# Stack of alternating GQA and MHA cross-attention layers with residuals

A Trainium2 kernel in raw Bass, and a series of changes to it. Each change is traced through the code, then its result is given.

Four streams of four layers fill 16 slots per trip: even slots hold GQA items (layers 0 and 2), odd slots MHA items (layers 1 and 3), and slot 1 holds a late item of the previous round. PE computes contexts, scores, values and outputs into the PSUM buffers `ring_c`, `so_flat`, `ring_t` and `misc`; DVE takes maxima, shifts, normalises and finishes; ACT does exponentials and high-part copies; Pool makes low parts; SP issues loads, DMA transposes and stores. In slot j the engines work on item j and on neighbours such as c = j + 1, p = j - 1, o = j - 2 and u = j - 3. Semaphores alone order the engines: `at` converts the increments per item in `PER_ITEM` into a running count to wait for. Trip 0 starts at slot -2, and trip NIT drains the last round in slots 0 to `TAIL` - 1 = 4.

## The inputs

The reference program's inputs, by name, type and shape:

~~~text
x: float32 [64, 128, 128]
ctx_2048: float32 [64, 77, 256]
mask_S_fk1: float32 [128]
mask_S_fk0: float32 [128]
L0_xattn_wq: float32 [128, 128]
L0_xattn_wk: float32 [256, 32]
L0_xattn_wv: float32 [256, 32]
L0_xattn_wo: float32 [128, 128]
L0_xattn_norm_w: float32 [128]
L1_xattn_Wq: float32 [128, 1024]
L1_xattn_Wk: float32 [256, 1024]
L1_xattn_Wv: float32 [256, 1024]
L1_xattn_Wo: float32 [1024, 128]
L1_xattn_bo: float32 [128]
L1_xattn_token_indices_A: int32 [2]
L1_xattn_token_indices_B: int32 [2]
L2_xattn_wq: float32 [128, 128]
L2_xattn_wk: float32 [256, 32]
L2_xattn_wv: float32 [256, 32]
L2_xattn_wo: float32 [128, 128]
L2_xattn_norm_w: float32 [128]
L3_xattn_Wq: float32 [128, 1024]
L3_xattn_Wk: float32 [256, 1024]
L3_xattn_Wv: float32 [256, 1024]
L3_xattn_Wo: float32 [1024, 128]
L3_xattn_bo: float32 [128]
L3_xattn_token_indices_A: int32 [2]
L3_xattn_token_indices_B: int32 [2]
~~~

## The kernel

This version passes the check below. Parts that the changes do not touch are left out, as marked.

~~~python
from contextlib import ExitStack
import numpy as np
import concourse.bass as bass
from concourse import mybir
ALU = mybir.AluOpType
ACT = mybir.ActivationFunctionType
AX_X = mybir.AxisListType.X
F32 = mybir.dt.float32
F16 = mybir.dt.float16
BF16 = mybir.dt.bfloat16
I32 = mybir.dt.int32
P = 128
H = 16
EPS = 1e-5
SUPPRESS = 20.0
STREAMS = 4
LAYERS = 4
SLOTS = STREAMS * LAYERS
PLACES = [0, 3, 8, 11]
ITEMS = [next((st, la, int(2 * st + PLACES[la] >= SLOTS)) for st in range(STREAMS) for la in range(LAYERS)
              if (2 * st + PLACES[la]) % SLOTS == j) for j in range(SLOTS)]
HI, LO = 0, 1
def build(nc, x_d, ctx_d, mask_a_d, mask_b_d, gqa_w, mha_w, out_d):
    B, T, D = x_d.shape
    S, C = ctx_d.shape[1:]
    KC = C // P
    GD = D // H
    KVG = gqa_w[0]["wk"].shape[1] // GD
    R = H // KVG
    INNER = mha_w[0]["Wq"].shape[1]
    MD = INNER // H
    NOC = INNER // P
    HPC = P // MD
    HS = H * S
    BANK = 512
    NIT = B // STREAMS
    TAIL = max(j for j in range(SLOTS) if ITEMS[j][2]) + 4
    assert T == P and D == P and GD * R * 4 == P and HS <= 3 * BANK
    W_GQA = 16.0
    W_M = 16.0
    W_V = 64.0
    W_P = 4096.0
    MHA_SCALE = float(MD) ** -0.5 / W_M
    Y_SCALE = 1.0 / (W_V * W_V)
    SS_MUL = GD * W_GQA ** 4 / D
    SS_ADD = GD * W_GQA ** 4 * EPS
    def stream(j):
        return ITEMS[j % SLOTS][0]
    def layer(j):
        return ITEMS[j % SLOTS][1]
    def is_gqa(j):
        return layer(j) % 2 == 0
    def following(j):
        return j + (3 if is_gqa(j) else 5)
    def m_place(h):
        return h % HPC * NOC + h // HPC
    def round_of(it, j):
        return it + j // SLOTS - ITEMS[j % SLOTS][2]
    def exists(it, j):
        return not isinstance(it, int) or 0 <= round_of(it, j) < NIT
    HEADS_G = BANK // S
    G_CHUNKS = [(h, min(H, h + HEADS_G)) for h in range(0, H, HEADS_G)]
    V_CHUNKS = [(n, n + BANK) for n in range(0, INNER, BANK)]
    HEADS_O = 6
    HALF = H // 2
    gqa_only, mha_only = (1, 0, 1, 0), (0, 1, 0, 1)
    dma = (16,) * 4
    first_only, last_only, each, two = (1, 0, 0, 0), (0, 0, 0, 1), (1, 1, 1, 1), (2, 2, 2, 2)
    NG = len(G_CHUNKS)
    n_ctx = (1, NG) * 2
    n_cv = (0, len(V_CHUNKS)) * 2
    n_o = (1, 2, 1, 2)
    mha_dma = (0, 16, 0, 16)
    whole = [h for h in (BANK // S, 2 * BANK // S, H)]
    MAX_STEPS = {True: [(0, H)], False: list(zip([0] + whole[:2], whole))}
    n_s = (1, 3, 1, 3)
    PER_ITEM = {
        "q_raw": gqa_only, "q_hi": gqa_only, "q_lo": gqa_only, "kb": gqa_only,
        "ms": gqa_only, "rstd": gqa_only, "sq": gqa_only, "xb": mha_only,
        "s_raw": n_s, "s_max": n_s, "s_sub": two, "p_exp": two, "p_hi": two, "p_lo": two,
        "ctx_raw": n_ctx, "ctx_hi": n_ctx, "ctx_lo": n_ctx,
        "cv_raw": n_cv, "cv_hi": n_cv, "cv_lo": n_cv,
        "turned_hi0": dma, "turned_hi1": dma, "turned_lo0": dma, "turned_lo1": dma,
        "ot_raw": gqa_only, "ot_hi": gqa_only, "ot_lo": gqa_only,
        "o_hi": mha_only, "o_lo": mha_only, "turned_o_hi": mha_dma, "turned_o_lo": mha_dma,
        "o_raw": n_o, "o_rcp": two, "o_norm": n_o,
        "yg_raw": gqa_only, "ym_raw": mha_only, "xg_f32": gqa_only, "xg_hi": gqa_only, "xg_lo": gqa_only,
        "xm_f32": mha_only, "xm_hi": mha_only, "xm_lo": mha_only,
        "x_in": first_only, "ct_raw": first_only, "ct_hi": first_only, "ct_lo": first_only,
        "xr_raw": last_only, "xr": last_only, "out": last_only,
    }
    def at(name, it, j, k):
        per = [PER_ITEM[name][ITEMS[n][1]] for n in range(SLOTS)]
        late = [PER_ITEM[name][ITEMS[n][1]] * ITEMS[n][2] for n in range(SLOTS)]
        it, j = it + j // SLOTS, j % SLOTS
        if isinstance(it, int) and it <= 0:
            return sum(per[:j]) - sum(late[:j]) + k if it == 0 else 0
        if isinstance(it, int) and it == NIT:
            return it * sum(per) - sum(late) + sum(late[:j]) + k
        return it * sum(per) - sum(late) + sum(per[:j]) + k
    def chunks(j):
        if is_gqa(j):
            return [(j + 1, "ctx", k) for k in range(NG)]
        return [(j + 1, "ctx", 0)] + [(j, "cv", k) for k in range(len(V_CHUNKS))]
    assert NG == 3 and len(V_CHUNKS) == 2
    def bank_of(j, fam, k):
        return k % 2 if fam == "cv" or not is_gqa(j) else 1
# ... lines 108 to 117 left out
    def x_sem(j, part):
        return ("xg_" if is_gqa(j) else "xm_") + part
    with ExitStack() as ctx:
        def sb(name, shape, dt):
            return ctx.enter_context(nc.sbuf_tensor(name, shape, dt))
        def ps(name, shape):
            return ctx.enter_context(nc.psum_tensor(name, shape, F32))
        def sem(name):
            return ctx.enter_context(nc.semaphore(name))
# ... lines 127 to 137 left out
        def in_arena(width, dt):
            words = width if dt == F32 else (width + 1) // 2
            view = arena[:, taken[0]:taken[0] + words]
            taken[0] += words
            assert taken[0] <= ARENA
            return view if dt == F32 else view.bitcast(dt)[:, 0:width]
# ... lines 144 to 209 left out
        V_COL = KVG * S
        X_IN, Y_GQA = slice(0, T), slice(P, 2 * P)
        X_RES = slice(2 * P, 2 * P + D)
        SS_COL = HS + 64
# ... lines 214 to 232 left out
        NB = len(prep_banks)
        NTQ = NOC // 4
        NTK = NOC * KC // 4
        NMM = H * KC // 4
        PREP = NTQ + NTK + NMM
        block = ctx.enter_context(nc.Block())
        @block.sync
        def _(sp):
# ... lines 241 to 273 left out
            def turn(it, j, part, half):
                x = (HI, LO)[part == "lo"]
                name = f"turned_{part}{half}"
                sp.wait_ge(sems["p_" + part], at("p_" + part, it, j, half + 1))
                sp.nop(nofuse=True)
                if part == "hi" and half == 0 and exists(it, j - 2):
                    sp.wait_ge(sems["o_raw"], at("o_raw", it, j - 2, n_o[layer(j - 2)]))
                    sp.nop(nofuse=True)
                if exists(it, j - 1):
                    sp.wait_ge(sems[name], at(name, it, j - 1, 16))
                    sp.nop(nofuse=True)
                hs = slice(half * HALF, (half + 1) * HALF)
                sp.dma_start(p_t[j % 2][:, x, hs, :], p_s[j % 2][:, x, hs, :].rearrange("p h s -> p (h s)"), transpose=True).then_inc(sems[name], 16)
            def turn_out(it, j):
                for x, part in ((HI, "hi"), (LO, "lo")):
                    sp.wait_ge(sems["o_" + part], at("o_" + part, it, j, 1))
                    sp.nop(nofuse=True)
                    if exists(it, j - 2):
                        sp.wait_ge(sems["ym_raw"], at("ym_raw", it, j - 2, 1))
                        sp.nop(nofuse=True)
                        sp.wait_ge(sems["turned_o_" + part], at("turned_o_" + part, it, j - 2, 16))
                        sp.nop(nofuse=True)
                    sp.dma_start(o_t[:, x, :, :], o_s[:, x, :], transpose=True).then_inc(sems["turned_o_" + part], 16)
            def slot(it, j):
                e, o, u = j + 2, j - 2, j - 3
                more = layer(e) == 0 and exists(it, e) and exists(it + 1, e)
                st, n = stream(e), round_of(it, e) + 1
                if not is_gqa(j) and exists(it, o):
                    turn_out(it, o)
                if more:
                    sp.wait_ge(sems["x_in"], at("x_in", it, e, 1))
                    sp.dma_start(x_nat[st][:, :], x_d[n * STREAMS + st, :, :]).then_inc(load_x[st], 16)
                    sp.wait_ge(sems["ct_raw"], at("ct_raw", it, e, 1))
                    sp.dma_start(ctx_nat[st][:, :], ctx_d[n * STREAMS + st, :, :]).then_inc(load_c[st], 16)
                if exists(it, j):
                    for part in ("hi", "lo"):
                        for half in range(2):
                            turn(it, j, part, half)
                if layer(u) == LAYERS - 1 and exists(it, u):
                    sp.wait_ge(sems["out"], at("out", it, u, 1))
                    sp.dma_start(out_d[round_of(it, u) * STREAMS + stream(u), :, :], y_out[stream(u)][:, :]).then_inc(stored[stream(u)], 16)
            for j in range(-2, SLOTS):
                slot(0, j)
            with sp.Fori(1, NIT - 2) as it:
                for j in range(SLOTS):
                    slot(it, j)
            for j in range(2 * SLOTS):
                slot(NIT - 2 + j // SLOTS, j % SLOTS)
            for j in range(TAIL):
                slot(NIT, j)
            for st in range(STREAMS):
                sp.wait_ge(stored[st], 16 * (NIT + 1))
        @block.gpsimd
        def _(pool):
# ... lines 328 to 336 left out
            for n in range(2):
                pool.memset(bias_r[n][:, :, :], 0.0).then_inc(consts_pool, 1)
                pool.memset(p_s[n][:, :, :, S:P], 0.0).then_inc(consts_pool, 1)
            pool.memset(log_w[:, :], float(np.log(W_P))).then_inc(consts_pool, 1)
            for n in range(2):
                pool.memset(v_gqa[n][:, :, :, :], 0.0).then_inc(pool_step, 1)
                pool.memset(v_mha[n][:, :, :, :], 0.0).then_inc(pool_step, 1)
            for n in range(STREAMS):
                pool.memset(y_out[n][:, :], 0.0).then_inc(stored[n], 16)
            pool.wait_ge(pool_step, 5)
            for n in range(2):
# ... lines 348 to 363 left out
            def slot(it, j):
                par, p, o, e, u = j % 2, j - 1, j - 2, j + 2, j - 3
                if is_gqa(j) and exists(it, j):
                    r = j // 2 % 2
                    pool.wait_ge(sems["ms"], at("ms", it, j, 1))
                    pool.tensor_tensor(rstd[:, r:r + 1], ms[:, r:r + 1], minus_half[:, :], ALU.pow).then_inc(sems["rstd"], 1)
                if is_gqa(o) and exists(it, o):
                    x_parts(it, following(o))
                if exists(it, j):
                    for k in range(2):
                        hs = slice(k * HALF, (k + 1) * HALF)
                        pool.wait_ge(sems["p_hi"], at("p_hi", it, j, k + 1))
                        pool.tensor_tensor(p_s[par][:, LO, hs, 0:S], probs[:, hs, :], p_s[par][:, HI, hs, 0:S], ALU.subtract).then_inc(sems["p_lo"], 1)
                if is_gqa(j):
                    if exists(it, e) and (layer(e) == 0 or exists(it, u)):
                        x_parts(it, e)
                    if exists(it, p):
                        pool.wait_ge(sems["o_hi"], at("o_hi", it, p, 1))
                        pool.tensor_tensor(o_s[:, LO, :], o_n, o_s[:, HI, :], ALU.subtract).then_inc(sems["o_lo"], 1)
# ... lines 383 to 392 left out
        def _(act):
            def high(out, in_, scale):
                return act.activation(out, in_, ACT.Copy, scale=scale)
            def split_out(n):
                act.wait_ge(load_vo, 32 * (n + 1))
                high(wv_m[n][:, HI], st_wv, W_V).then_inc(split_vo, 1)
                high(wo_m[n][:, HI], st_wo, W_V).then_inc(split_vo, 1)
            def fold_high(n):
                for c in range(NMM):
                    k = n * PREP + NTQ + NTK + c
                    act.wait_ge(prep_raw, k + 1)
                    high(m_w[n][:, HI].rearrange("p h k c -> p (h k c)")[:, c * BANK:(c + 1) * BANK], prep_banks[k % NB], W_M).then_inc(prep_hi, 1)
            split_out(0)
            fold_high(0)
            act.wait_ge(load_small, 16 * SMALL_LOADS)
            act.wait_ge(dve_ready, 1)
            for n in range(2):
                high(wq_r[n][:, HI], st_gq[:, n, :].rearrange("p (g a e) -> p g a e", g=KVG, a=1).to_broadcast([P, KVG, 4, R * GD]), W_GQA).then_inc(split_gqa, 1)
                for kc in range(KC):
                    high(wk_r[n][:, HI, kc], st_gk[:, n, kc, :].rearrange("p (g a e) -> p g a e", g=KVG, a=1).to_broadcast([P, KVG, 4 * R, GD]), W_GQA).then_inc(split_gqa, 1)
                high(wv_g[n][:, HI], st_gv[:, n, :, :], W_V).then_inc(split_gqa, 1)
                high(wo_g[n][:, HI], st_go[:, n, :], W_V).then_inc(split_gqa, 1)
            split_out(1)
            fold_high(1)
            def turn_context(it, j):
                act.wait_ge(sems["ct_raw"], at("ct_raw", it, j, 1))
                high(ctx_t[stream(j)][:, HI], ring_t[:, 1, 0:KC * S].rearrange("p (k s) -> p k s", s=S), 1.0).then_inc(sems["ct_hi"], 1)
            def context_chunk(it, j, fam, k):
                b = bank_of(j, fam, k)
                act.wait_ge(sems[fam + "_raw"], at(fam + "_raw", it, j, k + 1))
                if is_gqa(j):
                    if not (isinstance(it, int) and at("kb", it, j, 0) == 0):
                        act.wait_ge(sems["kb"], at("kb", it, j, 0))
                    high(k_rep[:, :, :], ring_c[:, b, 0:KVG * S].rearrange("p (g s) -> p g s", s=S), 1.0)
                    ins = high(v_gqa[j // 2 % 2][0:S, :, HI, 0:GD], ring_c[0:S, b, V_COL:V_COL + KVG * GD].rearrange("p (g d) -> p g d", d=GD), 1.0)
                elif fam == "ctx":
                    h0, h1 = G_CHUNKS[k]
                    ins = high(g_s[:, HI, h0 * S:h1 * S], ring_c[:, b, 0:(h1 - h0) * S], 1.0)
                else:
                    n0, n1 = V_CHUNKS[k]
                    ins = high(v_mha[j // 2 % 2][0:S, HI, n0 // MD:n1 // MD, 0:MD], ring_c[0:S, b, :].rearrange("p (h d) -> p h d", d=MD), 1.0)
                ins.then_inc(sems[fam + "_hi"], 1)
            def exponential(it, j, k):
                r, hs = j // 2 % 2, slice(k * HALF, (k + 1) * HALF)
                act.wait_ge(sems["s_sub"], at("s_sub", it, j, k + 1))
                act.activation(probs[:, hs, :], shifted[:, hs, :], ACT.Exp, bias=log_w[:, :],
                               scale=rstd[:, r:r + 1] if is_gqa(j) else MHA_SCALE).then_inc(sems["p_exp"], 1)
            def high_part(it, j, k):
                hs = slice(k * HALF, (k + 1) * HALF)
                act.wait_ge(sems["p_exp"], at("p_exp", it, j, k + 1))
                high(p_s[j % 2][:, HI, hs, 0:S], probs[:, hs, :], 1.0).then_inc(sems["p_hi"], 1)
            def exponentials(it, j):
                if is_gqa(j):
                    act.wait_ge(sems["rstd"], at("rstd", it, j, 1))
                if not (isinstance(it, int) and at("p_lo", it, j, 0) == 0):
                    act.wait_ge(sems["p_lo"], at("p_lo", it, j, 0))
                if exists(it, j - 2):
                    for name in ("hi0", "hi1", "lo0", "lo1"):
                        act.wait_ge(sems["turned_" + name], at("turned_" + name, it, j - 2, 16))
                exponential(it, j, 0)
                high_part(it, j, 0)
                exponential(it, j, 1)
            def slot(it, j):
                c, p, e, u = j + 1, j - 1, j + 2, j - 3
                mine = [a for a in chunks(j) if exists(it, a[0])]
                if is_gqa(j):
                    if exists(it, u) and layer(u) == LAYERS - 1:
                        act.wait_ge(sems["xr_raw"], at("xr_raw", it, u, 1))
                        if exists(it, u - 2) and layer(u - 2) == LAYERS - 1:
                            act.wait_ge(sems["out"], at("out", it, u - 2, 1))
                        if layer(e) == 0 and exists(it, e):
                            act.wait_ge(sems["ct_raw"], at("ct_raw", it, e, 1))
                        high(x_res[:, :], ring_t[:, 1, X_RES], 1.0).then_inc(sems["xr"], 1)
                    if layer(e) == 0 and exists(it, e):
                        turn_context(it, e)
                    for a in mine[:2]:
                        context_chunk(it, *a)
                    if exists(it, j):
                        exponentials(it, j)
                    for a in mine[2:]:
                        context_chunk(it, *a)
                    if exists(it, j):
                        high_part(it, j, 1)
                    if exists(it, p):
                        act.wait_ge(sems["o_norm"], at("o_norm", it, p, 2))
                        if exists(it, p - 2):
                            for part in ("hi", "lo"):
                                act.wait_ge(sems["turned_o_" + part], at("turned_o_" + part, it, p - 2, 16))
                        high(o_s[:, HI, :], o_n, 1.0).then_inc(sems["o_hi"], 1)
                    return
                if exists(it, c):
                    context_chunk(it, c, "ctx", 0)
                if exists(it, j):
                    exponentials(it, j)
                if exists(it, c):
                    act.wait_ge(sems["q_raw"], at("q_raw", it, c, 1))
                    high(q_rep[:, :, :], ring_t[:, 1, :].rearrange("p (g t) -> p g t", t=T), 1.0).then_inc(sems["q_hi"], 1)
                if exists(it, j):
                    high_part(it, j, 1)
                if exists(it, j):
                    context_chunk(it, j, "cv", 0)
                if exists(it, p):
                    act.wait_ge(sems["ot_raw"], at("ot_raw", it, p, 1))
                    high(o_tg[:, HI, :], ring_t[:, 0, 0:T], 1.0).then_inc(sems["ot_hi"], 1)
                if exists(it, j):
                    context_chunk(it, j, "cv", 1)
            for j in range(-2, SLOTS):
                slot(0, j)
            with act.Fori(1, NIT - 1) as it:
                for j in range(SLOTS):
                    slot(it, j)
# ... lines 504 to 508 left out
        def _(dve):
            def low(out, in_, scale, hi):
                return dve.scalar_tensor_tensor(out=out, in0=in_, scalar=scale, in1=hi, op0=ALU.mult, op1=ALU.subtract)
            steps = [0]
            def step(ins):
                steps[0] += 1
                ins.then_inc(dve_step, 1)
                dve.wait_ge(dve_step, steps[0])
            def turned_weights(n):
                for c in range(NTQ + NTK):
                    k = n * PREP + c
                    dve.wait_ge(prep_raw, k + 1)
                    dst = (wq_t if c < NTQ else wk_t).rearrange("p a b -> p (a b)")
                    o = (c if c < NTQ else c - NTQ) * BANK
                    dve.tensor_copy(dst[:, o:o + BANK], prep_banks[k % NB]).then_inc(prep_free, 1)
            def fold_low(n):
                for c in range(NMM):
                    k = n * PREP + NTQ + NTK + c
                    dve.wait_ge(prep_hi, n * NMM + c + 1)
                    part = slice(c * BANK, (c + 1) * BANK)
                    low(m_w[n][:, LO].rearrange("p h k c -> p (h k c)")[:, part], prep_banks[k % NB], W_M,
                        m_w[n][:, HI].rearrange("p h k c -> p (h k c)")[:, part]).then_inc(prep_free, 1)
            def split_out(n):
                dve.wait_ge(split_vo, 2 * (n + 1))
                low(wv_m[n][:, LO], st_wv, W_V, wv_m[n][:, HI]).then_inc(vo_free, 1)
                low(wo_m[n][:, LO], st_wo, W_V, wo_m[n][:, HI]).then_inc(vo_free, 1)
# ... lines 535 to 572 left out
            def split_gqa_weights():
                NSPLIT = 3 + KC
# ... lines 575 to 598 left out
            def turn_context(it, j):
                st = stream(j)
                dve.wait_ge(sems["ct_hi"], at("ct_hi", it, j, 1))
                low(ctx_t[st][:, LO], ring_t[:, 1, 0:KC * S].rearrange("p (k s) -> p k s", s=S), 1.0, ctx_t[st][:, HI]).then_inc(sems["ct_lo"], 1)
            def context_chunk(it, j, fam, k):
                b = bank_of(j, fam, k)
                dve.wait_ge(sems[fam + "_hi"], at(fam + "_hi", it, j, k + 1))
                if is_gqa(j):
                    raw = ring_c[:, b, 0:KVG * S].rearrange("p (g s) -> p g s", s=S)
                    v = v_gqa[j // 2 % 2]
                    low(k_rep[32:64], raw[32:64], 1.0, k_rep[32:64])
                    low(k_rep[96:128], raw[96:128], 1.0, k_rep[96:128])
                    ins = low(v[0:S, :, LO, 0:GD], ring_c[0:S, b, V_COL:V_COL + KVG * GD].rearrange("p (g d) -> p g d", d=GD), 1.0, v[0:S, :, HI, 0:GD])
                elif fam == "ctx":
                    h0, h1 = G_CHUNKS[k]
                    ins = low(g_s[:, LO, h0 * S:h1 * S], ring_c[:, b, 0:(h1 - h0) * S], 1.0, g_s[:, HI, h0 * S:h1 * S])
                else:
                    n0, n1 = V_CHUNKS[k]
                    v, hs = v_mha[j // 2 % 2], slice(n0 // MD, n1 // MD)
                    ins = low(v[0:S, LO, hs, 0:MD], ring_c[0:S, b, :].rearrange("p (h d) -> p h d", d=MD), 1.0, v[0:S, HI, hs, 0:MD])
                ins.then_inc(sems[fam + "_lo"], 1)
            def spread_keys(it, j):
                dve.wait_ge(sems["ctx_lo"], at("ctx_lo", it, j, 1))
                for r in range(R):
                    ins = dve.tensor_scalar(k_bd[:, :, r, :], k_rep[:, :, :], head_mask[:, r:r + 1], None, ALU.mult)
                ins.then_inc(sems["kb"], 1)
            def normalise(it, j, k):
                dve.wait_ge(sems["o_raw"], at("o_raw", it, j, k + 1))
                if is_gqa(j):
                    o = so_flat[:, 0:H * 2 * (GD + 1)].rearrange("p (h a d) -> p h a d", a=2, d=GD + 1)
                    r = den_r[:, 0:H].unsqueeze(2)
                    dst, width = o_ng[:, :].rearrange("p (h d) -> p h d", d=GD), [P, H, GD]
                    den = o[:, :, HI, GD:GD + 1]
                    dve.reciprocal(r, den)
                    dve.tensor_copy(dst, o[:, :, LO, 0:GD]).then_inc(sems["o_rcp"], 1)
                    dve.wait_ge(sems["o_rcp"], at("o_rcp", it, j, 1))
                    dve.tensor_tensor(dst, dst, o[:, :, HI, 0:GD], ALU.add).then_inc(sems["o_rcp"], 1)
                    dve.wait_ge(sems["o_rcp"], at("o_rcp", it, j, 2))
                    dve.tensor_tensor(dst, dst, r.to_broadcast(width), ALU.mult).then_inc(sems["o_norm"], 1)
                    return
                else:
                    b0, nb, nh = ((0, 2, HEADS_O), (2, 1, H - 2 * HEADS_O))[k]
                    o = so[:, b0:b0 + nb, 0:nh * (MD + 1)].rearrange("p b (h d) -> p b h d", d=MD + 1)
                    h0 = b0 * HEADS_O
                    r = den_r[:, h0:h0 + nb * nh].rearrange("p (b h a) -> p b h a", h=nh, a=1)
                    dst = o_n[:, h0 * MD:(h0 + nb * nh) * MD].rearrange("p (b h d) -> p b h d", h=nh, d=MD)
                    num, den, width = o[:, :, :, 0:MD], o[:, :, :, MD:MD + 1], [P, nb, nh, MD]
                    if k == 0 and exists(it, j - 2):
                        dve.wait_ge(sems["o_lo"], at("o_lo", it, j - 2, 1))
                dve.reciprocal(r, den).then_inc(sems["o_rcp"], 1)
                dve.wait_ge(sems["o_rcp"], at("o_rcp", it, j, k + 1))
                dve.tensor_tensor(dst, num, r.to_broadcast(width), ALU.mult).then_inc(sems["o_norm"], 1)
            def first_x(it, j):
                dve.wait_ge(sems["x_in"], at("x_in", it, j, 1))
                dve.tensor_copy(x_f[stream(j)][:, :], ring_t[:, 0, X_IN]).then_inc(sems["xg_f32"], 1)
            def finish(it, p):
                st = stream(p)
                if is_gqa(p):
                    dve.wait_ge(sems["yg_raw"], at("yg_raw", it, p, 1))
                else:
                    dve.wait_ge(sems["ym_raw"], at("ym_raw", it, p, 1))
                if layer(p) == LAYERS - 1:
                    dve.wait_ge(sems["xr"], at("xr", it, p, 1))
                    dve.wait_ge(stored[st], 16 * (round_of(it, p) + 1))
                    dve.scalar_tensor_tensor(out=y_out[st][:, :], in0=misc[:, 0:D], scalar=Y_SCALE, in1=x_res[:, :],
                                             op0=ALU.mult, op1=ALU.add).then_inc(sems["out"], 1)
                    return
                y, base = ring_t[:, 0, Y_GQA], x_f[st]
                if not is_gqa(p):
                    dve.wait_ge(sems["xb"], at("xb", it, p, 1))
                    y, base = misc[:, 0:T], x_b[st]
                dve.scalar_tensor_tensor(out=x_f[st][:, :], in0=y, scalar=Y_SCALE, in1=base[:, :],
                                         op0=ALU.mult, op1=ALU.add).then_inc(sems[x_sem(following(p), "f32")], 1)
            def softmax_shift(it, j):
                r = j // 2 % 2
                halves = [slice(k * HALF, (k + 1) * HALF) for k in range(2)]
                steps = MAX_STEPS[is_gqa(j)]
                for k, (h0, h1) in enumerate(steps):
                    dve.wait_ge(sems["s_raw"], at("s_raw", it, j, k + 1))
                    if is_gqa(j):
                        dve.tensor_scalar(ms[:, r:r + 1], so_flat[:, SS_COL:SS_COL + 1], SS_MUL, SS_ADD, ALU.mult, ALU.add).then_inc(sems["ms"], 1)
                    dve.tensor_reduce(row_max[:, h0:h1], s_view[:, h0:h1, :], AX_X, ALU.max).then_inc(sems["s_max"], 1)
                for k, hs in enumerate(halves):
                    last = max(n for n, (h0, h1) in enumerate(steps) if h0 < hs.stop)
                    dve.wait_ge(sems["s_max"], at("s_max", it, j, last + 1))
                    if k == 0 and not (isinstance(it, int) and at("p_exp", it, j, 0) == 0):
                        dve.wait_ge(sems["p_exp"], at("p_exp", it, j, 0))
                    dve.tensor_tensor(shifted[:, hs, :], s_view[:, hs, :], row_max[:, hs].unsqueeze(2).to_broadcast([P, HALF, S]),
                                      ALU.subtract).then_inc(sems["s_sub"], 1)
            def slot(it, j):
                c, p, o, e, u = j + 1, j - 1, j - 2, j + 2, j - 3
                mine = [a for a in chunks(j) if exists(it, a[0])]
                if exists(it, j):
                    softmax_shift(it, j)
                if is_gqa(j):
                    if exists(it, o):
                        finish(it, o)
                    if layer(e) == 0 and exists(it, e):
                        first_x(it, e)
                        turn_context(it, e)
                    for a in mine[:2]:
                        context_chunk(it, *a)
                    if exists(it, p):
                        normalise(it, p, 0)
                        normalise(it, p, 1)
                    for a in mine[2:]:
                        context_chunk(it, *a)
                    if exists(it, u):
                        finish(it, u)
                    return
                if exists(it, c):
                    context_chunk(it, c, "ctx", 0)
                    spread_keys(it, c)
                if exists(it, p):
                    normalise(it, p, 0)
                if exists(it, c):
                    dve.wait_ge(sems["q_hi"], at("q_hi", it, c, 1))
                    low(q_rep[64:128], ring_t[64:128, 1, :].rearrange("p (g t) -> p g t", t=T), 1.0, q_rep[64:128]).then_inc(sems["q_lo"], 1)
                if exists(it, j):
                    context_chunk(it, j, "cv", 0)
                if exists(it, p):
                    dve.wait_ge(sems["ot_hi"], at("ot_hi", it, p, 1))
                    low(o_tg[:, LO, :], ring_t[:, 0, 0:T], 1.0, o_tg[:, HI, :]).then_inc(sems["ot_lo"], 1)
                if exists(it, j):
                    context_chunk(it, j, "cv", 1)
            for j in range(-2, SLOTS):
                slot(0, j)
# ... lines 726 to 733 left out
        def _(pe):
            def split_product(out, terms):
                passes = [(a[x], b[y]) for a, b in terms for x, y in ((HI, HI), (HI, LO), (LO, HI))]
                for n, (a, b) in enumerate(passes):
                    ins = pe.matmul(out, a, b, start=(n == 0), stop=(n == len(passes) - 1))
                return ins
            def hl(f):
                return f(HI), f(LO)
# ... lines 742 to 770 left out
            def turn_context(it, j):
                st = stream(j)
                pe.wait_ge(load_c[st], 16 * (round_of(it, j) + 1))
                for kc in range(KC):
                    ins = pe.transpose(ring_t[:, 1, kc * S:(kc + 1) * S], ctx_nat[st][:, kc * P:(kc + 1) * P], ident[0:S, 0:S])
                ins.then_inc(sems["ct_raw"], 1)
            def turn_x(it, j):
                st = stream(j)
                pe.wait_ge(load_x[st], 16 * (round_of(it, j) + 1))
                pe.transpose(ring_t[:, 0, X_IN], x_nat[st][:, :], ident[:, :]).then_inc(sems["x_in"], 1)
            def context_chunk(it, j, fam, k):
                st, n = stream(j), layer(j) // 2
                b = bank_of(j, fam, k)
                if layer(j) == 0:
                    pe.wait_ge(sems["ct_lo"], at("ct_lo", it, j, 1))
                if last := bank_before(it, j, fam, k):
                    item, prev, i = last
                    pe.wait_ge(sems[prev + "_lo"], at(prev + "_lo", it, item, i + 1))
                ct = ctx_t[st]
                if is_gqa(j):
                    for g in range(KVG):
                        split_product(ring_c[:, b, g * S:(g + 1) * S],
                                      [(hl(lambda i: wk_r[n][:, i, kc, g].rearrange("p a d -> p (a d)")), hl(lambda i: ct[:, i, kc, :]))
                                       for kc in range(KC)])
                    ins = split_product(ring_c[0:S, b, V_COL:V_COL + KVG * GD],
                                        [(hl(lambda i: ct[:, i, kc, :]), hl(lambda i: wv_g[n][:, i, kc, :])) for kc in range(KC)])
                elif fam == "ctx":
                    h0, h1 = G_CHUNKS[k]
                    for h in range(h0, h1):
                        ins = split_product(ring_c[:, b, (h - h0) * S:(h - h0 + 1) * S],
                                            [(hl(lambda i: m_w[n][:, i, m_place(h), kc, :]), hl(lambda i: ct[:, i, kc, :])) for kc in range(KC)])
                else:
                    n0, n1 = V_CHUNKS[k]
                    ins = split_product(ring_c[0:S, b, :],
                                        [(hl(lambda i: ct[:, i, kc, :]), hl(lambda i: wv_m[n][:, i, kc, n0:n1])) for kc in range(KC)])
                ins.then_inc(sems[fam + "_raw"], 1)
            def values(it, j, k):
                if k == 0:
                    if not is_gqa(j):
                        pe.wait_ge(sems["cv_lo"], at("cv_lo", it, j, len(V_CHUNKS)))
                    else:
                        pe.wait_ge(sems["ctx_lo"], at("ctx_lo", it, j, 1))
                for part in ("hi", "lo"):
                    pe.wait_ge(sems[f"turned_{part}{k}"], at(f"turned_{part}{k}", it, j, 16))
                for h in range(k * HALF, (k + 1) * HALF):
                    if is_gqa(j):
                        v, o = v_gqa[j // 2 % 2][:, h // R], h * 2 * (GD + 1)
                        pe.matmul(so_flat[:, o:o + 2 * (GD + 1)], p_t[j % 2][:, HI, h, :], v[:, :, :].rearrange("p a d -> p (a d)"), start=True, stop=False)
                        ins = pe.matmul(so_flat[:, o:o + GD + 1], p_t[j % 2][:, LO, h, :], v[:, HI, :], start=False, stop=True)
                    else:
                        o = (h % HEADS_O) * (MD + 1)
                        out, v = so[:, h // HEADS_O, o:o + MD + 1], hl(lambda i: v_mha[j // 2 % 2][:, i, h, :])
                        ins = split_product(out, [(hl(lambda i: p_t[j % 2][:, i, h, :]), v)])
                    if h == H - 1 or (h == 2 * HEADS_O - 1 and not is_gqa(j)):
                        ins.then_inc(sems["o_raw"], 1)
            def turn_o(it, j):
                pe.wait_ge(sems["o_norm"], at("o_norm", it, j, 1))
                pe.transpose(ring_t[:, 0, 0:T], o_ng[:, :], ident[:, :]).then_inc(sems["ot_raw"], 1)
            def output(it, j):
                n = layer(j) // 2
                if is_gqa(j):
                    pe.wait_ge(sems["ot_lo"], at("ot_lo", it, j, 1))
                    split_product(ring_t[:, 0, Y_GQA], [(hl(lambda i: wo_g[n][:, i, :]), hl(lambda i: o_tg[:, i, :]))]).then_inc(sems["yg_raw"], 1)
                    return
                if exists(it, j - 2):
                    name, item = ("out", j - 2) if layer(j - 2) == LAYERS - 1 else ("xg_f32", following(j - 2))
                    pe.wait_ge(sems[name], at(name, it, item, 1))
                for part in ("hi", "lo"):
                    pe.wait_ge(sems["turned_o_" + part], at("turned_o_" + part, it, j, 16))
                terms = [(hl(lambda i: wo_m[n][:, i, c, :]), hl(lambda i: o_t[:, i, c, :])) for c in range(NOC)]
                if layer(j) == LAYERS - 1:
                    terms = [(b, a) for a, b in terms]
                split_product(misc[:, 0:P], terms).then_inc(sems["ym_raw"], 1)
            def scores(it, j):
                st, n = stream(j), layer(j) // 2
                if exists(it, j - 2):
                    pe.wait_ge(sems["o_norm"], at("o_norm", it, j - 2, n_o[layer(j - 2)]))
                if is_gqa(j):
                    pe.wait_ge(sems["sq"], at("sq", it, j, 1))
                    pe.matmul(so_flat[:, SS_COL:SS_COL + 1], x_sq[st][:, :], ones[:, :], start=True, stop=True)
                    pe.wait_ge(sems["kb"], at("kb", it, j, 1))
                    pe.wait_ge(sems["q_lo"], at("q_lo", it, j, 1))
                    kb = k_bd[:, :, :, :].rearrange("p g r s -> p (g r s)")
                    for g in range(KVG):
                        a = g * R * S
                        while a < (g + 1) * R * S:
                            e = min((g + 1) * R * S, (a // BANK + 1) * BANK)
                            ins = pe.matmul(so_flat[:, a:e], q_rep[:, g, :], kb[:, a:e], start=True, stop=True)
                            a = e
                    ins.then_inc(sems["s_raw"], 1)
                else:
                    pe.wait_ge(sems["xm_lo"], at("xm_lo", it, j, 1))
                    pe.wait_ge(sems["ctx_lo"], at("ctx_lo", it, j, len(G_CHUNKS)))
                    ind = bias_r[n][:, :, :].rearrange("p h s -> p (h s)")
                    for a in range(0, HS, BANK):
                        e = min(HS, a + BANK)
                        pe.matmul(so_flat[:, a:e], bias_l[:, :], ind[:, a:e], start=True, stop=False)
                        for x, y in ((HI, HI), (HI, LO), (LO, HI)):
                            ins = pe.matmul(so_flat[:, a:e], x_s[st][:, x, :], g_s[:, y, a:e], start=False, stop=(x == LO))
                        ins.then_inc(sems["s_raw"], 1)
            def queries(it, j):
                st, n = stream(j), layer(j) // 2
                pe.wait_ge(sems["xg_lo"], at("xg_lo", it, j, 1))
                for g in range(KVG):
                    ins = split_product(ring_t[:, 1, g * T:(g + 1) * T],
                                        [(hl(lambda i: wq_r[n][:, i, g].rearrange("p a d -> p (a d)")), hl(lambda i: x_s[st][:, i, :]))])
                ins.then_inc(sems["q_raw"], 1)
            def slot(it, j):
                c, p, o, e, u = j + 1, j - 1, j - 2, j + 2, j - 3
                mine = [a for a in chunks(j) if exists(it, a[0])]
                if exists(it, j):
                    scores(it, j)
                if is_gqa(j):
                    if exists(it, o):
                        pe.wait_ge(sems["ot_lo"], at("ot_lo", it, o, 1))
                    if exists(it, u) and layer(u) == LAYERS - 1:
                        pe.wait_ge(sems["xb"], at("xb", it, u, 1))
                        if exists(it, u - 2) and layer(u - 2) == LAYERS - 1:
                            pe.wait_ge(sems["xr"], at("xr", it, u - 2, 1))
                        pe.transpose(ring_t[:, 1, X_RES], x_b[stream(u)][:, :], ident[:, :]).then_inc(sems["xr_raw"], 1)
                    if layer(e) == 0 and exists(it, e):
                        turn_x(it, e)
                        turn_context(it, e)
                    for a in mine[:1]:
                        context_chunk(it, *a)
                    if exists(it, o):
                        output(it, o)
                    for a in mine[1:2]:
                        context_chunk(it, *a)
                else:
                    if exists(it, c):
                        context_chunk(it, c, "ctx", 0)
                    if exists(it, j):
                        context_chunk(it, j, "cv", 0)
                if exists(it, p):
                    if exists(it, j):
                        pe.wait_ge(sems["s_sub"], at("s_sub", it, j, 2))
                    values(it, p, 0)
                    values(it, p, 1)
                if is_gqa(j):
                    for a in mine[2:]:
                        context_chunk(it, *a)
                    if exists(it, u):
                        output(it, u)
                    return
                if exists(it, c):
                    if exists(it, j - 4) and layer(j - 4) == LAYERS - 1:
                        pe.wait_ge(sems["xr"], at("xr", it, j - 4, 1))
                    queries(it, c)
                if exists(it, j):
                    context_chunk(it, j, "cv", 1)
                if exists(it, p):
                    turn_o(it, p)
# ... lines 924 to 932 left out
CONSTS = 15
ARENA = 11484
SMALL_LOADS = 20
DVE_STEPS = 52
_GQA = ("wq", "wk", "wv", "wo", "norm_w")
_MHA = {"Wq": "Wq", "Wk": "Wk", "Wv": "Wv", "Wo": "Wo", "bo": "bo",
        "tok_a": "token_indices_A", "tok_b": "token_indices_B"}
def kernel(**inputs):
# ... lines 941 to 946 left out
    def given(name):
        a = _np.ascontiguousarray(inputs[name])
        arrays[f"in_{name}_dram"] = a
        return nc.dram_tensor(f"in_{name}_dram", a.shape, _mybir.dt.from_np(a.dtype), kind="ExternalInput").ap()
# ... lines 951 to 954 left out
    out = nc.dram_tensor("out_0_dram", x.shape, _mybir.dt.float32, kind="ExternalOutput").ap()
# ... lines 956 to 959 left out
~~~

## The check

Each version is built for the chip and then run in the instruction-level simulator with its race detector on. The run must end, and the outputs must be finite and agree with the reference within bounds. A version can fail by a data race (a PSUM bank conflict among them), a semaphore race, a deadlock, NaN or inf, wrong values, a read of memory that it has not written, or a refusal by the build. The simulator fills memory that was never written with NaN and refuses most reads of bytes that still belong to an earlier tile.

## Change 1, to the kernel above

~~~diff
--- before.py
+++ after.py
@@ -863,11 +863,13 @@
                     pe.wait_ge(sems["ctx_lo"], at("ctx_lo", it, j, len(G_CHUNKS)))
                     ind = bias_r[n][:, :, :].rearrange("p h s -> p (h s)")
                     for a in range(0, HS, BANK):
+                        if a == 2 * BANK:
+                            ins.then_inc(sems["s_raw"], 1)
                         e = min(HS, a + BANK)
                         pe.matmul(so_flat[:, a:e], bias_l[:, :], ind[:, a:e], start=True, stop=False)
                         for x, y in ((HI, HI), (HI, LO), (LO, HI)):
                             ins = pe.matmul(so_flat[:, a:e], x_s[st][:, x, :], g_s[:, y, a:e], start=False, stop=(x == LO))
-                        ins.then_inc(sems["s_raw"], 1)
+                    ins.then_inc(sems["s_raw"], 1)
             def queries(it, j):
                 st, n = stream(j), layer(j) // 2
                 pe.wait_ge(sems["xg_lo"], at("xg_lo", it, j, 1))
~~~

The MHA branch of scores now increments s_raw once before the third bank's matmuls and once after the loop, instead of once after each bank. Two things are to be checked: whether the s_raw increments of an MHA item add up to the count that PER_ITEM and softmax_shift expect, and whether each s_raw wait covers every so_flat column its tensor_reduce reads.

`"s_raw": n_s` still counts 1 per GQA item and 3 per MHA item. In trip 0 slot 1 holds the late item and does not exist, so the first MHA item is slot 3, behind two GQA items: `at("s_raw", 0, 3, k + 1)` gives 3, 4 and 5. `NG == 3` bounds S to 65..85, so the MHA loop runs over three banks, and the new lines increment after the second and after the third. The count stops at 1 + 1 + 2 = 4.

As to columns, the wait for 3 now follows banks 0 and 1, while the first `tensor_reduce` reads bank 0 only; the wait for 4 follows all three banks. What is read is covered.

The wait for 5 is never met. DVE stays in `softmax_shift` of slot 3 before any subtraction, so `s_sub` stays at 4. ACT's `exponential` awaits 5, `p_hi` stays at 4, and Pool and SP await 5. PE in slot 3 awaits `s_sub` 6 before `values`, so it never reaches the scores of slot 4, the next source of `s_raw`. The circle is closed.

Verdict: it deadlocks.

Result: the version deadlocked.

~~~text
DeadlockException: Deadlock detected!
simulate(): machine quiescent with 29 timeline(s) still parked — deadlock:
  core 0 I-129: parked on SemWait { wait: SyncWait { sync_type: semaphore, id: 112, ant_name: Some("p_hi"), wait_mode: sem_ge_imm, wait_value: Some(5), wait_reg: None }, receive_overhead_ns: 0 }
  core 0 I-2321: parked on SemWait { wait: SyncWait { sync_type: semaphore, id: 112, ant_name: Some("p_hi"), wait_mode: sem_ge_imm, wait_value: Some(5), wait_reg: None }, receive_overhead_ns: 35 }
  core 0 I-2323: parked on DeviceAcquire { device: Engine { engine: Pool, component: WAIT_STAGE }, role: OTHER, parts: DeviceParts { mask: 65535, mode: 0 } }
  core 0 I-2325: parked on DeviceAcquire { device: Engine { engine: Pool, component: WAIT_STAGE }, role: OTHER, parts: DeviceParts { mask: 65535, mode: 0 } }
[cut]
~~~

## Change 2, to the kernel above

~~~diff
--- before.py
+++ after.py
@@ -77,7 +77,7 @@
     PER_ITEM = {
         "q_raw": gqa_only, "q_hi": gqa_only, "q_lo": gqa_only, "kb": gqa_only,
         "ms": gqa_only, "rstd": gqa_only, "sq": gqa_only, "xb": mha_only,
-        "s_raw": n_s, "s_max": n_s, "s_sub": two, "p_exp": two, "p_hi": two, "p_lo": two,
+        "s_raw": two, "s_max": two, "s_sub": two, "p_exp": two, "p_hi": two, "p_lo": two,
         "ctx_raw": n_ctx, "ctx_hi": n_ctx, "ctx_lo": n_ctx,
         "cv_raw": n_cv, "cv_hi": n_cv, "cv_lo": n_cv,
         "turned_hi0": dma, "turned_hi1": dma, "turned_lo0": dma, "turned_lo1": dma,
@@ -432,26 +432,22 @@
                     n0, n1 = V_CHUNKS[k]
                     ins = high(v_mha[j // 2 % 2][0:S, HI, n0 // MD:n1 // MD, 0:MD], ring_c[0:S, b, :].rearrange("p (h d) -> p h d", d=MD), 1.0)
                 ins.then_inc(sems[fam + "_hi"], 1)
-            def exponential(it, j, k):
-                r, hs = j // 2 % 2, slice(k * HALF, (k + 1) * HALF)
-                act.wait_ge(sems["s_sub"], at("s_sub", it, j, k + 1))
-                act.activation(probs[:, hs, :], shifted[:, hs, :], ACT.Exp, bias=log_w[:, :],
-                               scale=rstd[:, r:r + 1] if is_gqa(j) else MHA_SCALE).then_inc(sems["p_exp"], 1)
-            def high_part(it, j, k):
-                hs = slice(k * HALF, (k + 1) * HALF)
-                act.wait_ge(sems["p_exp"], at("p_exp", it, j, k + 1))
-                high(p_s[j % 2][:, HI, hs, 0:S], probs[:, hs, :], 1.0).then_inc(sems["p_hi"], 1)
             def exponentials(it, j):
+                r = j // 2 % 2
                 if is_gqa(j):
                     act.wait_ge(sems["rstd"], at("rstd", it, j, 1))
                 if not (isinstance(it, int) and at("p_lo", it, j, 0) == 0):
                     act.wait_ge(sems["p_lo"], at("p_lo", it, j, 0))
-                if exists(it, j - 2):
-                    for name in ("hi0", "hi1", "lo0", "lo1"):
-                        act.wait_ge(sems["turned_" + name], at("turned_" + name, it, j - 2, 16))
-                exponential(it, j, 0)
-                high_part(it, j, 0)
-                exponential(it, j, 1)
+                for k in range(2):
+                    hs = slice(k * HALF, (k + 1) * HALF)
+                    act.wait_ge(sems["s_sub"], at("s_sub", it, j, k + 1))
+                    act.activation(probs[:, hs, :], shifted[:, hs, :], ACT.Exp, bias=log_w[:, :],
+                                   scale=rstd[:, r:r + 1] if is_gqa(j) else MHA_SCALE).then_inc(sems["p_exp"], 1)
+                    act.wait_ge(sems["p_exp"], at("p_exp", it, j, k + 1))
+                    if k == 0 and exists(it, j - 2):
+                        for name in ("hi0", "hi1", "lo0", "lo1"):
+                            act.wait_ge(sems["turned_" + name], at("turned_" + name, it, j - 2, 16))
+                    high(p_s[j % 2][:, HI, hs, 0:S], probs[:, hs, :], 1.0).then_inc(sems["p_hi"], 1)
             def slot(it, j):
                 c, p, e, u = j + 1, j - 1, j + 2, j - 3
                 mine = [a for a in chunks(j) if exists(it, a[0])]
@@ -471,8 +467,6 @@
                         exponentials(it, j)
                     for a in mine[2:]:
                         context_chunk(it, *a)
-                    if exists(it, j):
-                        high_part(it, j, 1)
                     if exists(it, p):
                         act.wait_ge(sems["o_norm"], at("o_norm", it, p, 2))
                         if exists(it, p - 2):
@@ -487,8 +481,6 @@
                 if exists(it, c):
                     act.wait_ge(sems["q_raw"], at("q_raw", it, c, 1))
                     high(q_rep[:, :, :], ring_t[:, 1, :].rearrange("p (g t) -> p g t", t=T), 1.0).then_inc(sems["q_hi"], 1)
-                if exists(it, j):
-                    high_part(it, j, 1)
                 if exists(it, j):
                     context_chunk(it, j, "cv", 0)
                 if exists(it, p):
@@ -672,15 +664,13 @@
             def softmax_shift(it, j):
                 r = j // 2 % 2
                 halves = [slice(k * HALF, (k + 1) * HALF) for k in range(2)]
-                steps = MAX_STEPS[is_gqa(j)]
-                for k, (h0, h1) in enumerate(steps):
+                for k, hs in enumerate(halves):
                     dve.wait_ge(sems["s_raw"], at("s_raw", it, j, k + 1))
-                    if is_gqa(j):
+                    if is_gqa(j) and k == 0:
                         dve.tensor_scalar(ms[:, r:r + 1], so_flat[:, SS_COL:SS_COL + 1], SS_MUL, SS_ADD, ALU.mult, ALU.add).then_inc(sems["ms"], 1)
-                    dve.tensor_reduce(row_max[:, h0:h1], s_view[:, h0:h1, :], AX_X, ALU.max).then_inc(sems["s_max"], 1)
+                    dve.tensor_reduce(row_max[:, hs], s_view[:, hs, :], AX_X, ALU.max).then_inc(sems["s_max"], 1)
                 for k, hs in enumerate(halves):
-                    last = max(n for n, (h0, h1) in enumerate(steps) if h0 < hs.stop)
-                    dve.wait_ge(sems["s_max"], at("s_max", it, j, last + 1))
+                    dve.wait_ge(sems["s_max"], at("s_max", it, j, k + 1))
                     if k == 0 and not (isinstance(it, int) and at("p_exp", it, j, 0) == 0):
                         dve.wait_ge(sems["p_exp"], at("p_exp", it, j, 0))
                     dve.tensor_tensor(shifted[:, hs, :], s_view[:, hs, :], row_max[:, hs].unsqueeze(2).to_broadcast([P, HALF, S]),
@@ -857,17 +847,19 @@
                             e = min((g + 1) * R * S, (a // BANK + 1) * BANK)
                             ins = pe.matmul(so_flat[:, a:e], q_rep[:, g, :], kb[:, a:e], start=True, stop=True)
                             a = e
-                    ins.then_inc(sems["s_raw"], 1)
+                    ins.then_inc(sems["s_raw"], 2)
                 else:
                     pe.wait_ge(sems["xm_lo"], at("xm_lo", it, j, 1))
                     pe.wait_ge(sems["ctx_lo"], at("ctx_lo", it, j, len(G_CHUNKS)))
                     ind = bias_r[n][:, :, :].rearrange("p h s -> p (h s)")
                     for a in range(0, HS, BANK):
+                        if a == 2 * BANK:
+                            ins.then_inc(sems["s_raw"], 1)
                         e = min(HS, a + BANK)
                         pe.matmul(so_flat[:, a:e], bias_l[:, :], ind[:, a:e], start=True, stop=False)
                         for x, y in ((HI, HI), (HI, LO), (LO, HI)):
                             ins = pe.matmul(so_flat[:, a:e], x_s[st][:, x, :], g_s[:, y, a:e], start=False, stop=(x == LO))
-                        ins.then_inc(sems["s_raw"], 1)
+                    ins.then_inc(sems["s_raw"], 1)
             def queries(it, j):
                 st, n = stream(j), layer(j) // 2
                 pe.wait_ge(sems["xg_lo"], at("xg_lo", it, j, 1))
~~~

The softmax maximum now runs over two head halves, with s_raw and s_max counted twice per item, and exponentials writes both p_hi halves itself. Two things are to be checked: whether the first s_raw increment of each layer kind follows all score columns of the first half, and whether the moved turned_ waits still precede every overwrite of p_s that the DMA of item j - 2 reads.

`NG == 3` makes `HEADS_G` 6 or 7, so S lies in 65..85: eight heads take 520 to 680 columns, sixteen take 1040 to 1360. The MHA loop runs at a = 0, 512 and 1024, and `if a == 2 * BANK:` puts the first increment on the last matmul of columns 512 to 1023. The Trainium skill's page "TensorE: Matmul & The Clock Gate" states that matmuls complete in program order, so columns 0 to 1023 are done, and the first half reads no third bank. The second increment follows every column. A GQA item adds 2 on its last score matmul, behind the `SS_COL` matmul too. Both kinds give two `s_raw` and two `s_max`, as `two` says.

The exponential now precedes the `turned_` waits, but it writes only `probs`, which the `p_lo` wait guards. ACT awaits all four `turned_` semaphores of item j - 2 at `k == 0`, ahead of both copies into the HI part of `p_s[j % 2]`. Pool writes the LO part only after `p_hi` of item j, hence after those waits. Every DMA read of j - 2 is finished first.

Verdict: it passes the check.

Result: the version passed the check.

## Change 3, on top of change 2

~~~diff
--- before.py
+++ after.py
@@ -71,9 +71,6 @@
     n_cv = (0, len(V_CHUNKS)) * 2
     n_o = (1, 2, 1, 2)
     mha_dma = (0, 16, 0, 16)
-    whole = [h for h in (BANK // S, 2 * BANK // S, H)]
-    MAX_STEPS = {True: [(0, H)], False: list(zip([0] + whole[:2], whole))}
-    n_s = (1, 3, 1, 3)
     PER_ITEM = {
         "q_raw": gqa_only, "q_hi": gqa_only, "q_lo": gqa_only, "kb": gqa_only,
         "ms": gqa_only, "rstd": gqa_only, "sq": gqa_only, "xb": mha_only,
@@ -305,13 +302,13 @@
                     sp.dma_start(x_nat[st][:, :], x_d[n * STREAMS + st, :, :]).then_inc(load_x[st], 16)
                     sp.wait_ge(sems["ct_raw"], at("ct_raw", it, e, 1))
                     sp.dma_start(ctx_nat[st][:, :], ctx_d[n * STREAMS + st, :, :]).then_inc(load_c[st], 16)
+                if layer(u) == LAYERS - 1 and exists(it, u):
+                    sp.wait_ge(sems["out"], at("out", it, u, 1))
+                    sp.dma_start(out_d[round_of(it, u) * STREAMS + stream(u), :, :], y_out[stream(u)][:, :]).then_inc(stored[stream(u)], 16)
                 if exists(it, j):
                     for part in ("hi", "lo"):
                         for half in range(2):
                             turn(it, j, part, half)
-                if layer(u) == LAYERS - 1 and exists(it, u):
-                    sp.wait_ge(sems["out"], at("out", it, u, 1))
-                    sp.dma_start(out_d[round_of(it, u) * STREAMS + stream(u), :, :], y_out[stream(u)][:, :]).then_inc(stored[stream(u)], 16)
             for j in range(-2, SLOTS):
                 slot(0, j)
             with sp.Fori(1, NIT - 2) as it:
@@ -443,6 +440,8 @@
                     act.wait_ge(sems["s_sub"], at("s_sub", it, j, k + 1))
                     act.activation(probs[:, hs, :], shifted[:, hs, :], ACT.Exp, bias=log_w[:, :],
                                    scale=rstd[:, r:r + 1] if is_gqa(j) else MHA_SCALE).then_inc(sems["p_exp"], 1)
+                for k in range(2):
+                    hs = slice(k * HALF, (k + 1) * HALF)
                     act.wait_ge(sems["p_exp"], at("p_exp", it, j, k + 1))
                     if k == 0 and exists(it, j - 2):
                         for name in ("hi0", "hi1", "lo0", "lo1"):
@@ -454,18 +453,16 @@
                 if is_gqa(j):
                     if exists(it, u) and layer(u) == LAYERS - 1:
                         act.wait_ge(sems["xr_raw"], at("xr_raw", it, u, 1))
-                        if exists(it, u - 2) and layer(u - 2) == LAYERS - 1:
-                            act.wait_ge(sems["out"], at("out", it, u - 2, 1))
                         if layer(e) == 0 and exists(it, e):
                             act.wait_ge(sems["ct_raw"], at("ct_raw", it, e, 1))
                         high(x_res[:, :], ring_t[:, 1, X_RES], 1.0).then_inc(sems["xr"], 1)
                     if layer(e) == 0 and exists(it, e):
                         turn_context(it, e)
-                    for a in mine[:2]:
+                    for a in mine[:1]:
                         context_chunk(it, *a)
                     if exists(it, j):
                         exponentials(it, j)
-                    for a in mine[2:]:
+                    for a in mine[1:]:
                         context_chunk(it, *a)
                     if exists(it, p):
                         act.wait_ge(sems["o_norm"], at("o_norm", it, p, 2))
@@ -686,22 +683,22 @@
                     if layer(e) == 0 and exists(it, e):
                         first_x(it, e)
                         turn_context(it, e)
-                    for a in mine[:2]:
+                    for a in mine[:1]:
                         context_chunk(it, *a)
+                    if exists(it, u):
+                        finish(it, u)
                     if exists(it, p):
                         normalise(it, p, 0)
                         normalise(it, p, 1)
-                    for a in mine[2:]:
+                    for a in mine[1:]:
                         context_chunk(it, *a)
-                    if exists(it, u):
-                        finish(it, u)
                     return
                 if exists(it, c):
                     context_chunk(it, c, "ctx", 0)
-                    spread_keys(it, c)
                 if exists(it, p):
                     normalise(it, p, 0)
                 if exists(it, c):
+                    spread_keys(it, c)
                     dve.wait_ge(sems["q_hi"], at("q_hi", it, c, 1))
                     low(q_rep[64:128], ring_t[64:128, 1, :].rearrange("p (g t) -> p g t", t=T), 1.0, q_rep[64:128]).then_inc(sems["q_lo"], 1)
                 if exists(it, j):
@@ -877,8 +874,6 @@
                         pe.wait_ge(sems["ot_lo"], at("ot_lo", it, o, 1))
                     if exists(it, u) and layer(u) == LAYERS - 1:
                         pe.wait_ge(sems["xb"], at("xb", it, u, 1))
-                        if exists(it, u - 2) and layer(u - 2) == LAYERS - 1:
-                            pe.wait_ge(sems["xr"], at("xr", it, u - 2, 1))
                         pe.transpose(ring_t[:, 1, X_RES], x_b[stream(u)][:, :], ident[:, :]).then_inc(sems["xr_raw"], 1)
                     if layer(e) == 0 and exists(it, e):
                         turn_x(it, e)
@@ -887,8 +882,8 @@
                         context_chunk(it, *a)
                     if exists(it, o):
                         output(it, o)
-                    for a in mine[1:2]:
-                        context_chunk(it, *a)
+                    if exists(it, u):
+                        output(it, u)
                 else:
                     if exists(it, c):
                         context_chunk(it, c, "ctx", 0)
@@ -900,10 +895,8 @@
                     values(it, p, 0)
                     values(it, p, 1)
                 if is_gqa(j):
-                    for a in mine[2:]:
+                    for a in mine[1:]:
                         context_chunk(it, *a)
-                    if exists(it, u):
-                        output(it, u)
                     return
                 if exists(it, c):
                     if exists(it, j - 4) and layer(j - 4) == LAYERS - 1:
~~~

Context chunks, output, finish, spread_keys and the output store are reordered, both exponentials precede the p_s copies, and ACT's out wait and PE's xr wait before the residual copies are removed. Two things are to be checked: whether ACT has read X_RES of ring_t before each next transpose overwrites it, and whether finish has read x_res before ACT's next copy into it.

PE transposes into `ring_t[:, 1, X_RES]` in slots 14, 0, 2 and 4, for u = 11, 13, 15 and the late item 1; ACT then copies it and increments `xr`. One PE wait on `xr` remains between such transposes: `pe.wait_ge(sems["xr"], at("xr", it, j - 4, 1))` in the odd slots, under `if exists(it, c)`. In slot 3 of trip NIT, c = 4 would be round NIT and does not exist, so the wait is skipped.

Between the transposes of slots 2 and 4 of that trip PE awaits `out` of item 13, `turned_o_` of item 15, `cv_lo` and `turned_` of item 1, and `xb`. ACT's share of these lies in its slots 0 and 1, before its `x_res` copy in slot 2. Nothing orders the slot 4 transpose behind that read of the same columns. The Trainium skill's page "PSUM — Partial Sum Buffer" states that such accesses to one bank and quadrant collide, unarbitrated.

`x_res` itself is safe: DVE runs `finish` of item 15 before `normalise` of item 1, and ACT awaits that `o_norm` in slot 2, before its copy in slot 4.

Verdict: it fails with a data race.

Result: the version failed with a data race.

~~~text
PsumBankConflict: PSUM bank conflict (core 0): PE WRITE(ring_t) and the earlier Activation READ(ring_t) both use PSUM bank 6, partitions 0-31, and nothing orders them: the earlier instruction is Activation instruction #2460 and engine PE is only synchronized with Activation instructions through #2459. Two engines may not access one 2048-byte PSUM bank within the same 32-partition quadrant at the same time, reads included and whether or not their bytes overlap (here partitions 0-127 on Activation and 0-127 on PE): the bank is one single-ported RAM per partition and the hardware does not arbitrate. On trn2 the NEFF runs to completion and NRT reports TRAINIUM_NC_ERROR_TYPE_PSUM_COLLISION (NRT_EXEC_COMPLETED_WITH_ERR, code 1004), a colliding read can return corrupted data and a colliding Activation or DVE write is mostly dropped; measured for every pairing of a PE write, an Activation read or write and a DVE read or write in one block, clean across quadrants and across banks. Order the two with a semaphore wait, or put them on different banks. (neuron-cc's scheduler fences such pairs, in a pass concourse does not run; Tile serializes the accesses to each PSUM bank.)
[cut]
~~~

## Change 4, to the kernel above

~~~diff
--- before.py
+++ after.py
@@ -469,10 +469,8 @@
                         context_chunk(it, *a)
                     if exists(it, j):
                         exponentials(it, j)
-                    for a in mine[2:]:
+                    for a in mine[1:]:
                         context_chunk(it, *a)
-                    if exists(it, j):
-                        high_part(it, j, 1)
                     if exists(it, p):
                         act.wait_ge(sems["o_norm"], at("o_norm", it, p, 2))
                         if exists(it, p - 2):
@@ -487,8 +485,6 @@
                 if exists(it, c):
                     act.wait_ge(sems["q_raw"], at("q_raw", it, c, 1))
                     high(q_rep[:, :, :], ring_t[:, 1, :].rearrange("p (g t) -> p g t", t=T), 1.0).then_inc(sems["q_hi"], 1)
-                if exists(it, j):
-                    high_part(it, j, 1)
                 if exists(it, j):
                     context_chunk(it, j, "cv", 0)
                 if exists(it, p):
@@ -672,15 +668,13 @@
             def softmax_shift(it, j):
                 r = j // 2 % 2
                 halves = [slice(k * HALF, (k + 1) * HALF) for k in range(2)]
-                steps = MAX_STEPS[is_gqa(j)]
-                for k, (h0, h1) in enumerate(steps):
+                for k, hs in enumerate(halves):
                     dve.wait_ge(sems["s_raw"], at("s_raw", it, j, k + 1))
-                    if is_gqa(j):
+                    if is_gqa(j) and k == 0:
                         dve.tensor_scalar(ms[:, r:r + 1], so_flat[:, SS_COL:SS_COL + 1], SS_MUL, SS_ADD, ALU.mult, ALU.add).then_inc(sems["ms"], 1)
-                    dve.tensor_reduce(row_max[:, h0:h1], s_view[:, h0:h1, :], AX_X, ALU.max).then_inc(sems["s_max"], 1)
+                    dve.tensor_reduce(row_max[:, hs], s_view[:, hs, :], AX_X, ALU.max).then_inc(sems["s_max"], 1)
                 for k, hs in enumerate(halves):
-                    last = max(n for n, (h0, h1) in enumerate(steps) if h0 < hs.stop)
-                    dve.wait_ge(sems["s_max"], at("s_max", it, j, last + 1))
+                    dve.wait_ge(sems["s_max"], at("s_max", it, j, k + 1))
                     if k == 0 and not (isinstance(it, int) and at("p_exp", it, j, 0) == 0):
                         dve.wait_ge(sems["p_exp"], at("p_exp", it, j, 0))
                     dve.tensor_tensor(shifted[:, hs, :], s_view[:, hs, :], row_max[:, hs].unsqueeze(2).to_broadcast([P, HALF, S]),
~~~

softmax_shift now takes its maxima over two head halves, ACT's second high_part calls are removed, and ACT's later context chunks start from mine[1:]. Two things are to be checked: whether every s_raw value awaited is reached and covers the score columns then read, for both layer kinds, and whether ACT still issues each p_hi half and each context chunk exactly once per item.

`PER_ITEM` keeps `"s_raw": n_s`, and `scores` gives one increment per GQA item, but `softmax_shift` now waits twice for every item. For slot 0 of trip 0 the awaited counts are 1 and 2, and `scores` has given 1. Slot 1 does not exist in trip 0, so the next increment would be that of slot 2. DVE holds at the second wait, before the loop of subtractions. `s_sub` stays 0, ACT's first `exponential` awaits 1, and Pool awaits `p_hi` 1.

PE goes on to slot 1 and enters `context_chunk` of item 2, layer 0, which awaits `ct_lo` 2. DVE issues that in `turn_context` of slot 0, behind `softmax_shift`. PE never reaches the scores of slot 2, so the circle is closed. For MHA items the first wait would cover 512 columns, while eight heads take at least 520.

On ACT, `mine[:2]` and then `mine[1:]` issue chunk 1 twice, four `ctx_hi` against three counted, and only `high_part(it, j, 0)` remains, one `p_hi` against two. Both lie behind the `s_sub` wait where ACT already stands.

Verdict: it deadlocks.

Result: the version deadlocked.

~~~text
DeadlockException: Deadlock detected!
simulate(): machine quiescent with 32 timeline(s) still parked — deadlock:
  core 0 I-2296: parked on SemWait { wait: SyncWait { sync_type: semaphore, id: 112, ant_name: Some("p_hi"), wait_mode: sem_ge_imm, wait_value: Some(1), wait_reg: None }, receive_overhead_ns: 35 }
  core 0 I-2298: parked on DeviceAcquire { device: Engine { engine: Pool, component: WAIT_STAGE }, role: OTHER, parts: DeviceParts { mask: 65535, mode: 0 } }
  core 0 I-2300: parked on DeviceAcquire { device: Engine { engine: Pool, component: WAIT_STAGE }, role: OTHER, parts: DeviceParts { mask: 65535, mode: 0 } }
  core 0 I-2301: parked on DeviceAcquire { device: Engine { engine: Pool, component: WAIT_STAGE }, role: OTHER, parts: DeviceParts { mask: 65535, mode: 0 } }
[cut]
~~~

## Change 5, on top of change 2

~~~diff
--- before.py
+++ after.py
@@ -71,9 +71,6 @@
     n_cv = (0, len(V_CHUNKS)) * 2
     n_o = (1, 2, 1, 2)
     mha_dma = (0, 16, 0, 16)
-    whole = [h for h in (BANK // S, 2 * BANK // S, H)]
-    MAX_STEPS = {True: [(0, H)], False: list(zip([0] + whole[:2], whole))}
-    n_s = (1, 3, 1, 3)
     PER_ITEM = {
         "q_raw": gqa_only, "q_hi": gqa_only, "q_lo": gqa_only, "kb": gqa_only,
         "ms": gqa_only, "rstd": gqa_only, "sq": gqa_only, "xb": mha_only,
@@ -443,6 +440,8 @@
                     act.wait_ge(sems["s_sub"], at("s_sub", it, j, k + 1))
                     act.activation(probs[:, hs, :], shifted[:, hs, :], ACT.Exp, bias=log_w[:, :],
                                    scale=rstd[:, r:r + 1] if is_gqa(j) else MHA_SCALE).then_inc(sems["p_exp"], 1)
+                for k in range(2):
+                    hs = slice(k * HALF, (k + 1) * HALF)
                     act.wait_ge(sems["p_exp"], at("p_exp", it, j, k + 1))
                     if k == 0 and exists(it, j - 2):
                         for name in ("hi0", "hi1", "lo0", "lo1"):
@@ -454,18 +453,16 @@
                 if is_gqa(j):
                     if exists(it, u) and layer(u) == LAYERS - 1:
                         act.wait_ge(sems["xr_raw"], at("xr_raw", it, u, 1))
-                        if exists(it, u - 2) and layer(u - 2) == LAYERS - 1:
-                            act.wait_ge(sems["out"], at("out", it, u - 2, 1))
                         if layer(e) == 0 and exists(it, e):
                             act.wait_ge(sems["ct_raw"], at("ct_raw", it, e, 1))
                         high(x_res[:, :], ring_t[:, 1, X_RES], 1.0).then_inc(sems["xr"], 1)
                     if layer(e) == 0 and exists(it, e):
                         turn_context(it, e)
-                    for a in mine[:2]:
+                    for a in mine[:1]:
                         context_chunk(it, *a)
                     if exists(it, j):
                         exponentials(it, j)
-                    for a in mine[2:]:
+                    for a in mine[1:]:
                         context_chunk(it, *a)
                     if exists(it, p):
                         act.wait_ge(sems["o_norm"], at("o_norm", it, p, 2))
@@ -686,22 +683,22 @@
                     if layer(e) == 0 and exists(it, e):
                         first_x(it, e)
                         turn_context(it, e)
-                    for a in mine[:2]:
+                    for a in mine[:1]:
                         context_chunk(it, *a)
+                    if exists(it, u):
+                        finish(it, u)
                     if exists(it, p):
                         normalise(it, p, 0)
                         normalise(it, p, 1)
-                    for a in mine[2:]:
+                    for a in mine[1:]:
                         context_chunk(it, *a)
-                    if exists(it, u):
-                        finish(it, u)
                     return
                 if exists(it, c):
                     context_chunk(it, c, "ctx", 0)
-                    spread_keys(it, c)
                 if exists(it, p):
                     normalise(it, p, 0)
                 if exists(it, c):
+                    spread_keys(it, c)
                     dve.wait_ge(sems["q_hi"], at("q_hi", it, c, 1))
                     low(q_rep[64:128], ring_t[64:128, 1, :].rearrange("p (g t) -> p g t", t=T), 1.0, q_rep[64:128]).then_inc(sems["q_lo"], 1)
                 if exists(it, j):
@@ -887,8 +884,8 @@
                         context_chunk(it, *a)
                     if exists(it, o):
                         output(it, o)
-                    for a in mine[1:2]:
-                        context_chunk(it, *a)
+                    if exists(it, u):
+                        output(it, u)
                 else:
                     if exists(it, c):
                         context_chunk(it, c, "ctx", 0)
@@ -900,10 +897,8 @@
                     values(it, p, 0)
                     values(it, p, 1)
                 if is_gqa(j):
-                    for a in mine[2:]:
+                    for a in mine[1:]:
                         context_chunk(it, *a)
-                    if exists(it, u):
-                        output(it, u)
                     return
                 if exists(it, c):
                     if exists(it, j - 4) and layer(j - 4) == LAYERS - 1:
~~~

Context chunks, output, finish and spread_keys are reordered across PE, ACT and DVE, both exponentials precede the p_s copies, and ACT's out wait before writing x_res is removed. Two things are to be checked: whether finish has read x_res of the previous last-layer item before ACT overwrites it, in every slot, and whether the new engine orders leave no cycle of waits among output, finish, normalise and context_chunk.

ACT copies into `x_res` in slots 14, 0, 2 and 4, for u = 11, 13, 15 and the late item 1. DVE now runs `finish(it, u)`, which reads it, before `normalise(it, p, 0)` and `normalise(it, p, 1)`. In the same slot, after its copy, ACT awaits `at("o_norm", it, p, 2)`. The Trainium skill's page "PSUM — Partial Sum Buffer" calls VectorE's queue strict FIFO, so those increments follow the read, and ACT's next copy follows them. Here p is 13, 15, 1 or 3, missing only in slot 4 of trip NIT, after which no copy comes.

In a GQA slot PE issues chunk 0, `output` of o and u, `values` of p, then the other chunks; ACT and DVE keep that chunk order. `output(it, u)` awaits `turned_o_`, issued by SP one slot earlier, and `finish` of u - 2, two slots earlier. `finish(it, u)` needs that output and the `xr` copy ahead of ACT's chunks. `normalise` needs `values`, whose only wait on this slot is `s_sub`, given first by DVE. The later `kb` is awaited by the next slot's `scores`. No wait points forward.

Verdict: it passes the check.

Result: the version passed the check.
